# A change to a kernel

A Trainium2 kernel in raw Bass. Each change is traced through the code before it is run; then its result is given, and at the end why.

## The inputs

From the reference program:

~~~python
kernel_name = 'mk_xattn_seq_d4_seqx_r8_687a22'
~~~

The reference program's inputs, by name, type and shape:

~~~text
x: float32 [4, 256, 256]
ctx_2048: float32 [4, 64, 256]
mask_BxS2_ik0: int32 [4, 64]
mask_BxS2_bf1: bool [4, 64]
L0_xattn_q_w: float32 [256, 256]
L0_xattn_q_b: float32 [256]
L0_xattn_kv_w: float32 [256, 512]
L0_xattn_kv_b: float32 [512]
L0_xattn_out_w: float32 [256, 256]
L0_xattn_out_b: float32 [256]
L0_xattn_postnorm_w: float32 [256]
L0_xattn_mlp_w1: float32 [256, 1024]
L0_xattn_mlp_b1: float32 [1024]
L0_xattn_mlp_w2: float32 [1024, 256]
L0_xattn_mlp_b2: float32 [256]
L1_xattn_ln1_scale: float32 [256]
L1_xattn_ln1_offset: float32 [256]
L1_xattn_wq1: float32 [256, 2048]
L1_xattn_bq1: float32 [2048]
L1_xattn_wk1: float32 [256, 2048]
L1_xattn_bk1: float32 [2048]
L1_xattn_wv1: float32 [256, 2048]
L1_xattn_bv1: float32 [2048]
L1_xattn_wo1: float32 [2048, 256]
L1_xattn_bo1: float32 [256]
L1_xattn_bias_k1: float32 [1, 1, 16, 128]
L1_xattn_bias_v1: float32 [1, 1, 16, 128]
L1_xattn_ln2_scale: float32 [256]
L1_xattn_ln2_offset: float32 [256]
L1_xattn_wq2: float32 [256, 2048]
L1_xattn_bq2: float32 [2048]
L1_xattn_wk2: float32 [256, 2048]
L1_xattn_bk2: float32 [2048]
L1_xattn_wv2: float32 [256, 2048]
L1_xattn_bv2: float32 [2048]
L1_xattn_wo2: float32 [2048, 256]
L1_xattn_bo2: float32 [256]
L1_xattn_bias_k2: float32 [1, 1, 16, 128]
L1_xattn_bias_v2: float32 [1, 1, 16, 128]
L1_xattn_ln_mlp_scale: float32 [256]
L1_xattn_ln_mlp_offset: float32 [256]
L1_xattn_w_fc1: float32 [256, 1024]
L1_xattn_b_fc1: float32 [1024]
L1_xattn_w_fc2: float32 [1024, 256]
L1_xattn_b_fc2: float32 [256]
L2_xattn_ln1_w: float32 [256]
L2_xattn_ln1_b: float32 [256]
L2_xattn_q_w: float32 [256, 256]
L2_xattn_q_b: float32 [256]
L2_xattn_k_w: float32 [256, 256]
L2_xattn_k_b: float32 [256]
L2_xattn_v_w: float32 [256, 256]
L2_xattn_v_b: float32 [256]
L2_xattn_cproj_w: float32 [256, 256]
L2_xattn_cproj_b: float32 [256]
L2_xattn_ln2_w: float32 [256]
L2_xattn_ln2_b: float32 [256]
L2_xattn_fc_w: float32 [256, 1024]
L2_xattn_fc_b: float32 [1024]
L2_xattn_proj_w: float32 [1024, 256]
L2_xattn_proj_b: float32 [256]
L3_xattn_ln1_scale: float32 [256]
L3_xattn_ln1_offset: float32 [256]
L3_xattn_wq1: float32 [256, 2048]
L3_xattn_bq1: float32 [2048]
L3_xattn_wk1: float32 [256, 2048]
L3_xattn_bk1: float32 [2048]
L3_xattn_wv1: float32 [256, 2048]
L3_xattn_bv1: float32 [2048]
L3_xattn_wo1: float32 [2048, 256]
L3_xattn_bo1: float32 [256]
L3_xattn_bias_k1: float32 [1, 1, 16, 128]
L3_xattn_bias_v1: float32 [1, 1, 16, 128]
L3_xattn_ln2_scale: float32 [256]
L3_xattn_ln2_offset: float32 [256]
L3_xattn_wq2: float32 [256, 2048]
L3_xattn_bq2: float32 [2048]
L3_xattn_wk2: float32 [256, 2048]
L3_xattn_bk2: float32 [2048]
L3_xattn_wv2: float32 [256, 2048]
L3_xattn_bv2: float32 [2048]
L3_xattn_wo2: float32 [2048, 256]
L3_xattn_bo2: float32 [256]
L3_xattn_bias_k2: float32 [1, 1, 16, 128]
L3_xattn_bias_v2: float32 [1, 1, 16, 128]
L3_xattn_ln_mlp_scale: float32 [256]
L3_xattn_ln_mlp_offset: float32 [256]
L3_xattn_w_fc1: float32 [256, 1024]
L3_xattn_b_fc1: float32 [1024]
L3_xattn_w_fc2: float32 [1024, 256]
L3_xattn_b_fc2: float32 [256]
~~~

## The kernel

This version passes the check below. Parts that the changes do not touch are left out, as marked.

~~~python
import numpy as np
from contextlib import ExitStack
import concourse.bass as bass
from concourse import mybir
F32 = mybir.dt.float32
F32R = mybir.dt.float32r
I32 = mybir.dt.int32
U8 = mybir.dt.uint8
ACT = mybir.ActivationFunctionType
ALU = mybir.AluOpType
AX = mybir.AxisListType
P = 128
D = 256
DH = D // P
B = 4
S = 256
C = 64
TOK = B * S
TILES = TOK // P
H = 16
PAIRS = H // 2
HD = 16
# ... lines 23 to 25 left out
KEYS0 = S + C
VO = HD + 1
MASKED = -1.0e30
# ... lines 29 to 31 left out
COLS = {}
def _col(name, n):
    COLS[name] = (sum(w for _, w in COLS.values()), n)
for _l, _i in ATTN:
    _col(f"{_l}_bq{_i}", 2 * H)
    for _v in ("bk", "bv", "bias_k"):
        _col(f"{_l}_{_v}{_i}", H)
    _col(f"{_l}_ln{_i}_scale", DH)
    _col(f"{_l}_ln{_i}_offset", DH)
for _l in ("L1", "L3"):
# ... lines 42 to 52 stand in the diff
_col("L2_ln1_w", DH)
_col("L2_ln1_b", DH)
_col("L2_q_b", 4)
_col("L2_k_b", 4)
_col("L2_v_b", DH)
_col("L2_ln2_w", DH)
_col("L2_ln2_b", DH)
_col("L2_fc_b", FT)
_col("zero", DH)
# ... lines 62 to 79 left out
def build(nc, t):
    ctx = ExitStack()
    with ctx:
        def sb(name, shape, dt=F32):
            return ctx.enter_context(nc.sbuf_tensor(name, shape, dt))
# ... lines 85 to 91 stand in the diff
        ident = sb("ident", [P, P])
        perm = sb("perm", [VO, VO])
        ones = sb("ones", [2, P])
# ... lines 95 to 117 stand in the diff
        Ab = sb("Ab", [P, DH, 2, H])
        cb = sb("cb", [2, 2, PAIRS, 4, C], F32R)
        cbb = sb("cbb", [2, 2, H], F32R)
        cb_round = sb("cb_round", [2, B * C + 1], F32R)
# ... lines 122 to 147 left out
        qT2 = arena[:, 4096:5120].rearrange("p (k m n) -> p k m n", k=2, m=4)
        on = arena[:, 5120:5632].rearrange("p (k n) -> p k n", k=2)
        oT = sb("oT", [P, 2, DH, P])
        hid = arena[:, 0:4096].rearrange("p (k f n) -> p k f n", k=2, f=FT)
        ps = ctx.enter_context(nc.psum_tensor("ps", [P, 8, 512], F32))
# ... lines 153 to 159 stand in the diff
        in_ring = [sem(f"in_ring{i}") for i in range(RING)]
        stored = sem("stored")
        pool_set = sem("pool_set")
        consts_ready = sem("consts_ready")
        mask_ready = sem("mask_ready")
        ones_ready = sem("ones_ready")
        xb_ready = sem("xb_ready")
        proj_ps = sem("proj_ps")
        proj_act = sem("proj_act")
        proj_dve = sem("proj_dve")
        s0_ps = sem("s0_ps")
# ... lines 171 to 178 stand in the diff
        t0_ps = sem("t0_ps")
        pt0_act = sem("pt0_act")
        pt0_dve = sem("pt0_dve")
        kv_ps = sem("kv_ps")
# ... lines 183 to 209 left out
        rows_done = sem("rows_done")
# ... lines 211 to 215 left out
        oT_ready = sem("oT_ready")
# ... lines 217 to 225 left out
        def col(name, i=0, n=1):
            at = COLS[name][0] + i
            return cols[:, at:at + n]
# ... lines 229 to 241 left out
        NJ = len(JOBS)
        NJ0 = NJ - 8
        def act_jobs(n):
            return (n + 1) // 2
        OUT0 = 2 * PAIRS + 4
        block = ctx.enter_context(nc.Block())
# ... lines 248 to 261 stand in the diff
            sp.dma_start(brow[:, :, :], t["brow"]).then_inc(in_w0, 16)
            def load_mlp(l):
                if l > 0:
                    sp.wait_ge(rows_done, rows_before(f"M{l - 1}") + B)
                sp.dma_start(w1[:, :, :], t["w1"][l]).then_inc(in_mlp, 16)
                sp.dma_start(w2[:, :, :], t["w2"][l]).then_inc(in_mlp, 16)
            def load_keys(a):
                if a > 0:
                    sp.wait_ge(vwb_ps, 2 * a - 1)
                sp.dma_start(bvz[:, :, :], t["bvz"][a]).then_inc(in_bv, 16)
                for h in range(H):
                    n = a * H + h
                    if n >= RING:
                        sp.wait_ge(head_used, n - RING + 1)
                    sp.dma_start(ring[:, n % RING, :], t["heads"][a, h]).then_inc(in_ring[n % RING], 16)
# ... lines 277 to 280 left out
            sp.wait_ge(head_used, 2 * H)
            sp.dma_start(wp2, t["wp2"]).then_inc(in_l2, 16)
            sp.dma_start(vw2, t["vw2"]).then_inc(in_l2, 16)
            load_mlp(2)
            sp.wait_ge(rows_done, rows_before("M2"))
# ... lines 286 to 288 left out
            for b in range(B):
                sp.wait_ge(rows_done, rows_before("M3") + b + 1)
                sp.dma_start(t["out"][b], x[:, 2 * b:2 * b + 2, :]).then_inc(stored, 16)
            sp.wait_ge(stored, 16 * B)
        @block.gpsimd
        def _(pool):
# ... lines 295 to 297 left out
            g.memset(ones[:, :], 1.0).then_inc(pool_set, 1)
            g.memset(e16[:, :], 0.0).then_inc(pool_set, 1)
            g.memset(e16q[:, :], 0.0).then_inc(pool_set, 1)
            g.memset(e48[:, :], 0.0).then_inc(pool_set, 1)
# ... lines 302 to 314 left out
            g.memset(e16[:, HD:VO], 1.0).then_inc(pool_set, 1)
            g.memset(e16q[:, :].rearrange("p (q r) -> p q r", q=4)[:, :, HD:HD + 1], 1.0).then_inc(pool_set, 1)
            g.memset(e48[:, :].rearrange("p (q r) -> p q r", q=2)[:, :, 48:49], 1.0).then_inc(pool_set, 1)
            pool.wait_ge(pool_set, 16)
            g.memset(VC[0:C, :, :, 0, HD:VO], 1.0).then_inc(pool_set, 1)
            pool.wait_ge(pool_set, 17)
            g.memset(VC[C:P, :, :, 1, HD:VO], 1.0).then_inc(pool_set, 1)
            pool.wait_ge(pool_set, 18)
            g.memset(neg_half[:, :], -0.5).then_inc(consts_ready, 1)
# ... lines 324 to 359 stand in the diff
                g.tensor_tensor(rstd[:, k, 0:width], var[:, k, 0:width], neg_half[:, 0:width], ALU.pow)\
                    .then_inc(rstd_ready, 1)
            def first_norms(a):
                power(f"T{a}", 0, 1)
                power(f"T{a}", 1, 1)
            def tokens(a):
                for n in range(TILES):
                    k = n % 2
                    if n + 2 < TILES:
                        power(f"T{a}", n + 2, 1)
                    pool.wait_ge(rinv_ready, 8 * a + n + 1)
                    pm = prob[:, k, 0:H // 2 * C].rearrange("p (h c) -> p h c", c=C)
                    g.tensor_tensor(pm, pm, rinv[:, k, 0:H // 2].unsqueeze(2).broadcast_to([P, H // 2, C]), ALU.mult)
                    pb = prob[:, k, H * C:H * C + H]
                    g.tensor_tensor(pb, pb, rinv[:, k, :], ALU.mult).then_inc(p_ready, 1)
# ... lines 375 to 413 left out
        def _(pe):
            mm = nc.tensor.matmul
            def project(lo, hi):
                for n in range(lo, hi):
                    kind, l, i, j = JOBS[n]
                    if n >= 7:
                        pe.wait_ge(proj_act if (n - 7) % 2 == 0 else proj_dve, (n - 7) // 2 + 1)
                    o = ps[:, n % 7, :]
                    if kind == "kc":
# ... lines 423 to 429 stand in the diff
                            m = mm(o[:, 0:D], ctxD[:, d, i, :], w[:, d, :], start=(d == 0), stop=(d == 1))
                        m.then_inc(proj_ps, 1)
                    else:
                        rows = kinT[:, :, i // 2, C + (i % 2) * P:C + (i % 2 + 1) * P]
                        for d in range(DH):
# ... lines 435 to 457 stand in the diff
                    pe.wait_ge(kq_ready, 2 * pair + 2)
                    if n >= 2:
                        pe.wait_ge(p0_ready, n - 1)
                    for e in range(2):
                        j = 2 * u + e
                        q = KQ[C * e:C * e + C, pair % 3, 1, u * P:(u + 1) * P]
                        kc = KQ[C * e:C * e + C, pair % 3, 0, 0:C]
                        lat = KQ[C * e:C * e + C, pair % 3, 0, C:KEYS0]
                        if e == 0:
                            mm(ps[:, j, 0:S], q, lat, start=True, stop=True)
                            mm(ps[:, j, S:KEYS0], q, kc, start=True, stop=True)
                        else:
                            last = mm(ps[:, j, 0:KEYS0], q, KQ[C * e:C * e + C, pair % 3, 0, :], start=True, stop=True)
                    last.then_inc(s0_ps, 1)
# ... lines 472 to 480 left out
                def values(n):
                    pair, b, r, u = pair_of(n)
# ... lines 483 to 488 left out
                    mm(o, pT[:, k, 2, :], VC[:, b, r, :, :].rearrange("p e c -> p (e c)"), start=True, stop=False)
                    for e in range(2):
                        for v in range(2):
                            last = mm(o[:, e * VO:(e + 1) * VO], pT[:, k, 3 * e + v, :], V0[:, 2 * b + v, 2 * r + e, :],
                                      start=False, stop=(e == 1 and v == 1))
                    last.then_inc(pv0_ps, 1)
                def output_turn(g):
                    pe.wait_ge(pv0_used, 2 * PAIRS * (g // 2 + 1))
                    for d in range(DH):
                        last = nc.tensor.transpose(ps[:, 7, d * P:(d + 1) * P], on0[:, g, d * P:(d + 1) * P], ident[:, :])
# ... lines 499 to 536 stand in the diff
                    output(g)
            def heads_kv(a, h):
                n = a * H + h
# ... lines 540 to 544 left out
                for d in range(DH):
                    mm(ps[:, k, 0:B * C], w[:, d * P:(d + 1) * P], ctxT[:, 0, d, :], start=(d == 0), stop=(d == 1))
                for d in range(DH):
                    last = mm(ps[:, k, 256:512], w[:, 256 + d * P:256 + (d + 1) * P], ctxT[:, h % 2, d, :],
# ... lines 549 to 558 left out
            def keys(a, seq):
                l, i = ATTN[a]
                def products(h):
# ... lines 562 to 569 left out
                    mm(ps[0:2, 4, 0:B * C + 1], col(f"{l}_bq{i}", 2 * h, 2), KT[:, k, :], start=True, stop=True).then_inc(a_ps, 1)
                    pe.wait_ge(v_ready, n + 1)
                    if h == 0:
                        pe.wait_ge(rows_done, rows_before(f"T{a}"))
# ... lines 574 to 582 left out
                    mm(ps[0:VO, 7, 0:D], bvz[:, h, :], w[:, 768:1024], start=(h == 0), stop=False).then_inc(head_used, 1)
# ... lines 584 to 591 left out
                mm(ps[0:VO, 7, 0:D], e16[:, :], bo[:, a, :], start=False, stop=True).then_inc(vwb_ps, 1)
            def tokens(a, seq):
                base = seq * TILES
                pe.wait_ge(a_ready, H * (a + 1))
                pe.wait_ge(ones_ready, 1)
                def odd_bias_rows():
# ... lines 598 to 600 left out
                    mm(ps[0:VO, 6, 0:D], perm[:, :], VWb[:, 0, :], start=True, stop=True).then_inc(vwb_ps, 1)
                def scores(g):
# ... lines 603 to 606 left out
                    for half in range(2):
# ... lines 608 to 610 left out
                        cols_of = slice(4 * half, 4 * half + 4)
# ... lines 612 to 622 left out
                    mm(ps[:, 2, 0:H], ones_r[:, :], cbb[:, b % 2, :], start=False, stop=True).then_inc(s_ps, 1)
# ... lines 624 to 635 left out
                def output(g):
                    n, k, b = base + g, g % 2, g // 2
                    pe.wait_ge(pT_act, n + 1)
                    pe.wait_ge(pT_dve, 8 * a + g + 1)
                    if g == 0:
                        pe.wait_ge(vwb_ready, 2 * a + 2)
                    if g >= 1:
                        pe.wait_ge(rows_done, rows_before(f"T{a}") + g)
                    for c in range(PAIRS):
                        mm(ps[:, 6, 0:D], pT[:, k, c, :], VW[:, b, c, :], start=(c == 0), stop=False)
                    mm(ps[:, 6, 0:D], pT[0:VO, k, 8, :], VWb[:, b % 2, :], start=False, stop=True).then_inc(o_ps, 1)
# ... lines 647 to 661 left out
            def attend2(seq):
                base = seq * TILES
                pe.wait_ge(rows_done, rows_before("L2"))
                pe.wait_ge(in_l2, 32)
                project(NJ0, NJ)
                pe.wait_ge(proj_act, act_jobs(NJ))
                pe.wait_ge(proj_dve, NJ // 2)
# ... lines 669 to 693 left out
                def values(g):
                    n, k, b = base + g, g % 2, g // 2
                    pe.wait_ge(pT_act, n + 1)
                    for r in range(PAIRS):
                        at = 256 + r % 4 * 2 * VO
# ... lines 699 to 701 left out
                def output(g):
                    pe.wait_ge(oT_ready, TILES + g + 1)
                    for d in range(DH):
                        last = mm(ps[:, 3, 256:512], oT[:, g % 2, d, :], vw2[:, 1, d, :], start=(d == 0), stop=(d == 1))
                    last.then_inc(o_ps, 1)
                def turns(gz, go):
                    if 1 <= gz <= TILES:
                        pe.wait_ge(h_ready, base + gz)
                    if 1 <= go <= TILES:
                        pe.wait_ge(oT_ready, TILES + go)
# ... lines 712 to 726 left out
                for i in range(TILES + 3):
# ... lines 728 to 731 left out
                    if i >= 4:
                        pe.wait_ge(rows_done, rows_before("L2") + i - 3)
# ... lines 734 to 745 left out
            def mlp(l):
# ... lines 747 to 768 left out
                def down(b):
                    k = b % 2
                    pe.wait_ge(hid_ready, (base + b + 1) * FT)
                    if b >= 1:
                        pe.wait_ge(rows_done, rows_before(f"M{l}") + b)
                    for u in range(2):
                        for f in range(FT):
                            last = mm(ps[:, 5 + u, 0:D], hid[:, k, f, u * P:(u + 1) * P], w2[:, f, :],
# ... lines 777 to 779 left out
                pe.wait_ge(rows_done, rows_before(f"M{l}"))
                for i in range(B + 1):
                    if i < B:
                        up(i)
                    elif l % 2 == 0:
                        pe.wait_ge(hid_ready, (base + B - 1) * FT + 4)
                        heads_kv(l, 0)
                        heads_kv(l, 1)
                    if i + 1 < B:
# ... lines 789 to 798 stand in the diff
            tokens(0, 0)
            keys(1, 1)
            tokens(1, 1)
# ... lines 802 to 809 left out
        def job_out(eng, copy, n):
            kind, l, i, j = JOBS[n]
            o = ps[:, n % 7, :]
            pre = "L0" if l == 0 else "L2"
            if kind == "kc":
                return copy(KC[:, i, :], o[:, 0:B * C], col(f"{pre}_k_b", i))
            if kind == "v0":
                return copy(V0[:, i, :, 0:HD], o[:, 0:D].rearrange("p (h c) -> p h c", h=H), None)
            ov = o[:, 0:D].rearrange("p (r e c) -> p r e c", r=PAIRS, e=2)
            copy(VC[0:C, i, :, 0, 0:HD], ov[0:C, :, 0, :], None)
            return copy(VC[C:P, i, :, 1, 0:HD], ov[C:P, :, 1, :], None)
        @block.scalar
        def _(act):
            a_ = nc.scalar.activation
            def copy(out, in_, bias):
# ... lines 825 to 843 stand in the diff
                    act.wait_ge(t0_ps, n - 1)
                for e in range(2):
                    j = 2 * (n % 2) + e
                    last = a_(prob[:, n % 2, e * KEYS0:(e + 1) * KEYS0], ps[:, j, 0:KEYS0], ACT.Exp,
                              bias=nb[:, n % 2, 1, e:e + 1], scale=1.0 / HD)
                last.then_inc(p0_ready, 1)
            def copy0(n):
# ... lines 851 to 854 left out
                a_(pT[:, k, 3:5, :], ps[:, 5, 0:2 * P].rearrange("p (c n) -> p c n", c=2), ACT.Copy).then_inc(pt0_act, 1)
            def turned_o(n, bias, at):
                k = n % 2
                act.wait_ge(oT_ps, n + 1)
                for d in range(DH):
# ... lines 860 to 869 stand in the diff
                if 2 <= i < N + 2:
# ... lines 871 to 876 stand in the diff
                k = n % 2
                act.wait_ge(zT_ps, n + 1)
                for d in range(DH):
                    last = a_(hT[:, k, d, 0:P], ps[:, bank, d * P:(d + 1) * P], ACT.Identity,
                              scale=col(scale, d), bias=col(offset, d))
                last.then_inc(h_ready, 1)
            def mlp(l, scale, offset, bias, gelu):
                base = l * B
                def turned(b):
                    k = b % 2
                    act.wait_ge(zmT_ps, base + b + 1)
                    for d in range(DH):
                        last = a_(hT[:, k, d, :], ps[:, 4, d * 256:(d + 1) * 256], ACT.Identity,
                                  scale=col(scale, d), bias=col(offset, d))
                    last.then_inc(hm_ready, 1)
                turned(0)
                for b in range(B):
                    if b >= 2:
                        act.wait_ge(f2_ps, base + b - 1)
                    for f in range(FT):
                        if f % 2 == 0:
                            act.wait_ge(f1_ps, (base + b) * FT + f + 2)
                        a_(hid[:, b % 2, f, :], ps[:, f // 2, (f % 2) * 256:(f % 2 + 1) * 256], gelu,
                           bias=col(bias, f)).then_inc(hid_ready, 1)
# ... lines 901 to 924 left out
            def tokens(a, seq):
                base = seq * TILES
                l, i = ATTN[a]
                for g in range(TILES + 1):
                    if g >= 1:
                        n, k = base + g - 1, (g - 1) % 2
                        act.wait_ge(pT_ps, n + 1)
                        a_(pT[:, k, 0:4, :], ps[:, 3, :].rearrange("p (c n) -> p c n", c=4), ACT.Copy).then_inc(pT_act, 1)
                    if g + 1 < TILES:
                        scaled(base + g + 1, f"{l}_ln{i}_scale", f"{l}_ln{i}_offset")
                    if g < TILES:
                        n, k = base + g, g % 2
                        act.wait_ge(sub_half, 8 * a + g + 1)
                        a_(prob[:, k, 0:HALF], prob[:, k, 0:HALF], ACT.Exp, scale=float(HK) ** -0.5).then_inc(e_half, 1)
# ... lines 939 to 941 left out
            def attend2(seq):
                base = seq * TILES
                for n in range(NJ0, NJ, 2):
                    act.wait_ge(proj_ps, n + 1)
                    job_out(act, copy, n).then_inc(proj_act, 1)
# ... lines 947 to 981 left out
        def _(dve):
            v = nc.vector
            steps = [0]
            def link(ins):
                steps[0] += 1
                ins.then_inc(dve_step, 1)
                dve.wait_ge(dve_step, steps[0])
            def copy(out, in_, bias):
# ... lines 990 to 1005 stand in the diff
                    dve.wait_ge(p0_ready, n - 1)
                j = 2 * (n % 2)
                link(v.tensor_reduce(nb[:, n % 2, 0, :], ps[:, j:j + 2, 0:KEYS0], AX.X, ALU.max))
                v.tensor_scalar(nb[:, n % 2, 1, :], nb[:, n % 2, 0, :], -1.0 / HD, None, ALU.mult).then_inc(nb_ready, 1)
# ... lines 1010 to 1015 left out
            def normal0(n):
                pair, k = n // 2, n % 2
                b, r = pair // PAIRS, pair % PAIRS
                dve.wait_ge(pv0_ps, n + 1)
                o = ps[:, 6, 0:2 * VO].rearrange("p (h c) -> p h c", h=2)
                link(v.reciprocal(rinv[:, k, 0:2], o[:, :, HD]))
                v.tensor_tensor(on0[:, 2 * b + k, 2 * HD * r:2 * HD * (r + 1)].rearrange("p (h c) -> p h c", h=2),
                                o[:, :, 0:HD], rinv[:, k, 0:2].unsqueeze(2).broadcast_to([P, 2, HD]), ALU.mult)\
                    .then_inc(pv0_used, 1)
            def rows0(g):
                dve.wait_ge(o_ps, g + 1)
                dve.wait_ge(xb_ready, g + 1)
                v.tensor_tensor(x0[:, g, :], ps[:, 7, 256:512], x0[:, g, :], ALU.add).then_inc(rows_done, 1)
            N = TILES * PAIRS
            for i in range(N + 4):
                if i < N:
                    max0(i)
                if i >= 4:
# ... lines 1034 to 1039 stand in the diff
                if rms:
                    link(v.tensor_tensor_reduce(sq[:, :], src, src, 1.0 / D, 0.0, ALU.mult, ALU.add, mv[:, k, u, 1:2]))
                else:
                    link(v.bn_stats(stat[:, k, u, :], src))
                    link(v.bn_aggr(mv[:, k, u, :], stat[:, k, u, :]))
                return v.tensor_scalar(var[:, k, u:u + 1], mv[:, k, u, 1:2], 1e-6 if rms else 1e-5, None, ALU.add)
            def normalise(dst, src, k, u, rms):
                if rms:
                    return v.tensor_scalar(dst, src, rstd[:, k, u:u + 1], None, ALU.mult)
                return v.tensor_scalar(dst, src, mv[:, k, u, 0:1], rstd[:, k, u:u + 1], ALU.subtract, ALU.mult)
            def mlp_spread(l, b):
                src, rms = (x0, True) if l == 0 else (x, False)
# ... lines 1052 to 1063 left out
            def mlp(l):
                base = l * B
                dve.wait_ge(rows_done, rows_before(f"M{l}"))
                mlp_spread(l, 1)
                mlp_z(l, 1)
                for b in range(B):
# ... lines 1070 to 1072 left out
                    if l == 1 and b == B - 1:
                        dve.wait_ge(zmT_ps, base + B)
                        dve.wait_ge(rows_done, rows_before("M1") + B // 2 + 1)
# ... lines 1076 to 1078 left out
                    v.tensor_tensor(x[:, 2 * b:2 * b + 2, :], ps[:, 5:7, 0:D], x[:, 2 * b:2 * b + 2, :], ALU.add)\
                        .then_inc(rows_done, 1)
# ... lines 1081 to 1087 left out
            def keys(a, seq):
                dve.wait_ge(rows_done, rows_before(f"T{a}"))
# ... lines 1090 to 1092 left out
                for h in range(H):
# ... lines 1094 to 1102 left out
                    def parts(dst, lo, hi, fold):
                        return v.scalar_tensor_tensor(dst, fold(ps[0:2, 4, lo:hi]), cols[0:2, CBP:CBP + 1],
                                                      fold(cb_round[:, lo:hi].bitcast(F32)), ALU.mult, ALU.add)
# ... lines 1106 to 1108 left out
                    for e in range(2):
                        at = h ^ e
# ... lines 1111 to 1126 left out
            def tokens(a, seq):
                base = seq * TILES
                for g in range(TILES + 1):
# ... lines 1130 to 1133 left out
                    if g == TILES and a % 2 == 1:
                        dve.wait_ge(rows_done, rows_before(f"T{a}") + 2)
# ... lines 1136 to 1147 left out
                    if g < TILES:
# ... lines 1149 to 1157 left out
                        v.tensor_tensor(pm[0], main[0], of(mx2, 0), ALU.subtract).then_inc(sub_half, 1)
                        v.tensor_tensor(pm[1], main[1], of(mx2, 1), ALU.subtract)
                        v.tensor_tensor(pb, ps[:, 2, 0:H], mx2[:, k, :], ALU.subtract).then_inc(s_used, 1)
# ... lines 1161 to 1170 left out
                        v.tensor_tensor(pm[1], pm[1], of(rinv, 1), ALU.mult).then_inc(p_half, 1)
                    if g >= 1:
                        dve.wait_ge(o_ps, TILES + base + g)
                        v.tensor_tensor(x[:, g - 1, :], ps[:, 6, 0:D], x[:, g - 1, :], ALU.add).then_inc(rows_done, 1)
            def attend2(seq):
                base = seq * TILES
                dve.wait_ge(rows_done, rows_before("L2"))
                for n in range(NJ0 + 1, NJ, 2):
                    dve.wait_ge(proj_ps, n + 1)
                    job_out(dve, copy, n).then_inc(proj_dve, 1)
# ... lines 1181 to 1185 left out
                def values(g):
# ... lines 1187 to 1191 left out
                    v.tensor_tensor(on[:, k, :].rearrange("p (q h c) -> p q h c", q=2, h=PAIRS), o[:, :, :, 0:HD],
                                    rk.unsqueeze(3).broadcast_to([P, 2, PAIRS, HD]), ALU.mult).then_inc(on_ready, 1)
                tile_z("L2", base + 2, 2)
                queries(0)
                for i in range(TILES + 3):
# ... lines 1197 to 1208 left out
                    if i == TILES:
                        dve.wait_ge(rows_done, rows_before("L2") + 2)
# ... lines 1211 to 1213 left out
                    if i >= 3:
# ... lines 1215 to 1217 left out
                        v.tensor_tensor(x[:, g, :], ps[:, 3, 256:512], x[:, g, :], ALU.add).then_inc(rows_done, 1)
# ... lines 1219 to 1225 left out
            dve.wait_ge(rows_done, 2)
# ... lines 1227 to 1242 left out
            mlp(3)
def _halves(w):
    return np.ascontiguousarray(np.asarray(w).reshape(-1, P, w.shape[-1]).transpose(1, 0, 2))
def _padded(w):
# ... lines 1247 to 1264 stand in the diff
    out[:, HD] = row16
    return out.reshape(4, P).T
def _layout(i):
    i = {k.replace("_xattn_", "_"): np.asarray(v) for k, v in i.items()}
    f = np.float32
    kvw = i["L0_kv_w"].reshape(D, D, 2)
    kvb = i["L0_kv_b"].reshape(D, 2)
    kin = np.concatenate([i["ctx_2048"], i["x"]], axis=1)
    kinT = _halves(np.ascontiguousarray(kin.reshape(B * KEYS0, D).T)).reshape(P, DH, B, KEYS0)
    cT = np.ascontiguousarray(i["ctx_2048"].reshape(B * C, D).T)
    cTs = np.ascontiguousarray(cT.reshape(D, 2, 2, C)[:, :, ::-1].reshape(D, B * C))
    cD = np.repeat(cT.reshape(D, B, 1, C), 2, axis=2).reshape(D, B * 2 * C)
    cols = np.zeros((P, NCOLS), f)
    for name, (at, n) in COLS.items():
        if name == "zero":
            continue
# ... lines 1281 to 1296 stand in the diff
            v = _padded_bias(i[name], 1.0)
        elif name == "L2_k_b":
            v = _padded_bias(i[name], 0.0)
        else:
            v = i[name].reshape(n, P).T
        cols[:, at:at + n] = v
    brow = np.stack([i[r] for r in ROWS])
    heads = np.zeros((4, H, P, WIDTH), f)
    bvz = np.zeros((4, P, H, VO), f)
    for a, (l, k) in enumerate(ATTN):
        wk = i[f"{l}_wk{k}"].reshape(DH, P, H, HK).transpose(2, 1, 0, 3).reshape(H, P, D)
        wv = i[f"{l}_wv{k}"].reshape(DH, P, H, HK).transpose(2, 1, 0, 3).reshape(H, P, D)
        wqT = i[f"{l}_wq{k}"].T.reshape(H, HK, D)
        wo = i[f"{l}_wo{k}"].reshape(H, HK, D)
        heads[a] = np.concatenate([wk, wv, wqT, wo], axis=2)
        bv = i[f"{l}_bias_v{k}"].reshape(H, HK)
        for h in range(H):
            bvz[a, :, h, h] = bv[h]
    return {
        "ctxT": np.stack([_halves(cT), _halves(cTs)], axis=1),
        "ctxD": _halves(cD).reshape(P, DH, B, 2 * C),
        "kinT": kinT,
        "x": np.ascontiguousarray(i["x"].reshape(TILES, P, D).transpose(1, 0, 2)),
        "cols": cols,
# ... lines 1321 to 1328 stand in the diff
        "vw2": np.stack([_halves(i["L2_v_w"]), _halves(i["L2_cproj_w"])], axis=1),
        "brow": brow,
        "w1": np.stack([_halves(i[k]) for k in ("L0_mlp_w1", "L1_w_fc1", "L2_fc_w", "L3_w_fc1")]),
        "w2": np.stack([_halves(i[k]) for k in ("L0_mlp_w2", "L1_w_fc2", "L2_proj_w", "L3_w_fc2")]),
# ... lines 1333 to 1335 left out
def kernel(**inputs):
    import concourse.bacc as bacc
    from concourse.bass_utils import run_bass_kernel_spmd
    nc = bacc.Bacc("TRN2", target_bir_lowering=False, num_devices=1)
    arrays, t = {}, {}
    for name, a in _layout(inputs).items():
# ... lines 1342 to 1347 stand in the diff
    build(nc, t)
    r = run_bass_kernel_spmd(nc, [arrays], core_ids=[0])
    return r.results[0]["out_0_dram"]
~~~

## The check

Each version is built for the chip and then run in the instruction-level simulator with its race detector on. The run must end, and the outputs must be finite and agree with the reference within bounds. A version can fail by a data race, a semaphore race, a deadlock, NaN or inf, wrong values, a read of memory that it has not written, or a refusal by the build. The simulator fills memory that was never written with NaN and refuses most reads of bytes that still belong to an earlier tile.

## Change 1, to the kernel above

~~~diff
--- before.py
+++ after.py
@@ -42,11 +42,10 @@
     _col(f"{_l}_ln_mlp_scale", DH)
     _col(f"{_l}_ln_mlp_offset", DH)
     _col(f"{_l}_b_fc1", FT)
-_col("L0_q_b", PAIRS)
-_col("L0_k_b", PAIRS)
+_col("L0_q_b", DH)
+_col("L0_k_b", DH)
 _col("cb_parts", 2)
-_col("q_parts", 2)
-_col("k_parts", 2)
+_col("row48", 1)
 _col("L0_v_b", DH)
 _col("L0_postnorm_w", DH)
 _col("L0_mlp_b1", FT)
@@ -85,7 +84,6 @@
         def sem(name):
             return ctx.enter_context(nc.semaphore(name))
         x = sb("x", [P, TILES, D])
-        x0 = sb("x0", [P, TILES, D])
         ctxT = sb("ctxT", [P, 2, DH, B * C])
         cols = sb("cols", [P, NCOLS])
         brow = sb("brow", [P, len(ROWS), D])
@@ -95,23 +93,25 @@
         ones_r = sb("ones_r", [2, P], F32R)
         e16 = sb("e16", [1, VO])
         e16q = sb("e16q", [1, P])
-        e48 = sb("e48", [1, P])
-        mask_i = sb("mask_i", [1, B * C], I32)
+        e48 = sb("e48", [P, P])
+        mask_i = sb("mask_i", [P, B * C], I32)
         mask_u = sb("mask_u", [1, B * C], U8)
-        mask = sb("mask", [1, 2, B * C])
+        mask = sb("mask", [P, 2, B * C])
         arena = sb("arena", [P, 16384])
         A = arena[:, 0:8192].rearrange("p (d g r s k) -> p d g r s k", d=DH, g=2, r=PAIRS, s=4)
         VW = arena[:, 8192:16384].rearrange("p (b r n) -> p b r n", b=B, r=PAIRS)
         on0 = arena[:, 0:2048].rearrange("p (t n) -> p t n", t=TILES)
         kinT = arena[:, 2048:4608].rearrange("p (d b n) -> p d b n", d=DH, b=B)
-        ws0 = arena[:, 4608:8704].rearrange("p (d w r n) -> p d w r n", d=DH, w=2, r=PAIRS)
+        w0 = arena[:, 4608:5632].rearrange("p (w d n) -> p w d n", w=2, d=DH)
         V0 = arena[:, 8704:8704 + TILES * H * VO].rearrange("p (t h c) -> p t h c", t=TILES, h=H)
         vw0 = arena[:, 10880:10880 + DH * D].rearrange("p (d n) -> p d n", d=DH)
         ow0 = arena[:, 11392:11392 + DH * D].rearrange("p (d n) -> p d n", d=DH)
+        copies_f = arena[:, 11904:12416].rearrange("p (w c n) -> p w c n", w=2, c=2)
+        x0 = arena[:, 12416:14464].rearrange("p (t n) -> p t n", t=TILES)
+        HL = sb("HL", [P, DH, 2, KEYS0 + S], F32R)
+        copies = sb("copies", [P, 2, 2, P], F32R)
         KQ = sb("KQ", [P, 3, 2, KEYS0], F32R)
         kq_full = sb("kq_full", [P, 2, KEYS0])
-        kq_round = sb("kq_round", [P, 2, KEYS0], F32R)
-        kq_rest = sb("kq_rest", [P, 2, KEYS0])
         KC = arena[:, 5632:6656].rearrange("p (m n) -> p m n", m=4)
         VC = sb("VC", [P, B, PAIRS, 2, VO])
         ctxD = sb("ctxD", [P, DH, B, 2 * C])
@@ -153,7 +153,7 @@
         in_vec = sem("in_vec")
         in_act = sem("in_act")
         in_w0 = sem("in_w0")
-        in_ws = sem("in_ws")
+        in_base = sem("in_base")
         in_mlp = sem("in_mlp")
         in_bv = sem("in_bv")
         in_l2 = sem("in_l2")
@@ -171,8 +171,11 @@
         nb_ready = sem("nb_ready")
         p0_ready = sem("p0_ready")
         kq_ps = sem("kq_ps")
-        kq_copied = sem("kq_copied")
-        kq_step = sem("kq_step")
+        base_ps = sem("base_ps")
+        base_copied = sem("base_copied")
+        hl_step = sem("hl_step")
+        hl_ready = sem("hl_ready")
+        copies_ready = sem("copies_ready")
         kq_ready = sem("kq_ready")
         pv0_ps = sem("pv0_ps")
         pv0_used = sem("pv0_used")
@@ -248,14 +251,16 @@
         MLPS = {"M0": ("L0", 0), "M1": ("L1", 1), "M2": ("L2", 2), "M3": ("L3", 3)}
         @block.sync
         def _(sp):
-            sp.dma_start(ctxD[:, :, :, :], t["ctxD"]).then_inc(in_act, 16)
-            sp.dma_start(kinT, t["kinT"]).then_inc(in_act, 16)
-            sp.dma_start(vw0, t["vw0"]).then_inc(in_act, 16)
+            sp.dma_start(w0, t["w0"]).then_inc(in_base, 16)
+            sp.dma_start(kinT[:, :, 0, :], t["kinT"][:, :, 0, :]).then_inc(in_base, 16)
             sp.dma_start(cols[:, :], t["cols"]).then_inc(in_vec, 16)
+            sp.dma_start(copies_f, t["copies"]).then_inc(in_vec, 16)
             sp.dma_start(mask_i[:, :], t["mask_i"]).then_inc(in_vec, 16)
             sp.dma_start(mask_u[:, :], t["mask_u"]).then_inc(in_vec, 16)
             sp.dma_start(bo[:, :, :], t["bo"]).then_inc(in_vec, 16)
-            sp.dma_start(ws0, t["ws0"]).then_inc(in_ws, 16)
+            sp.dma_start(vw0, t["vw0"]).then_inc(in_act, 16)
+            sp.dma_start(ctxD[:, :, :, :], t["ctxD"]).then_inc(in_act, 16)
+            sp.dma_start(kinT[:, :, 1:B, :], t["kinT"][:, :, 1:B, :]).then_inc(in_act, 16)
             sp.dma_start(ctxT[:, :, :, :], t["ctxT"]).then_inc(in_w0, 16)
             sp.dma_start(ow0, t["ow0"]).then_inc(in_w0, 16)
             sp.dma_start(x[:, :, :], t["x"]).then_inc(in_w0, 16)
@@ -324,36 +329,19 @@
             pool.wait_ge(consts_ready, 1)
             def add_row(dst, n, name):
                 g.tensor_tensor(dst[:, n, :], x[:, n, :], brow[:, ROWS.index(name), :], ALU.add).then_inc(xb_ready, 1)
-            pool.wait_ge(in_vec, 64)
+            pool.wait_ge(in_vec, 80)
             def keys(a, heads):
                 for h in heads:
                     n = a * H + h
                     if n >= 2:
                         pool.wait_ge(a_ps, n - 1)
                     else:
-                        pool.wait_ge(in_vec, 64)
+                        pool.wait_ge(in_vec, 80)
                     l, i = ATTN[a]
                     g.tensor_copy(KT[:, n % 2, B * C:B * C + 1], col(f"{l}_bias_k{i}", h)).then_inc(kb_ready, 1)
-            def parts(n):
-                pair, w, k = n // 2, n % 2, n % 2
-                width = S if w else KEYS0
-                pat = "q_parts" if w else "k_parts"
-                full = kq_full[:, k, 0:width]
-                pool.wait_ge(kq_copied, n + 1)
-                g.tensor_scalar(kq_round[:, k, 0:width], full, col(pat, 1), None, ALU.mult).then_inc(kq_step, 1)
-                g.tensor_scalar(kq_rest[:, k, 0:width], full, col(pat, 0), None, ALU.mult).then_inc(kq_step, 1)
-                pool.wait_ge(kq_step, 2 * n + 2)
-                if pair >= 3:
-                    pool.wait_ge(s0_ps, 2 * (pair - 3) + 2)
-                g.tensor_tensor(KQ[:, pair % 3, w, 0:width], kq_rest[:, k, 0:width],
-                                kq_round[:, k, 0:width].bitcast(F32), ALU.add).then_inc(kq_ready, 1)
-            for n in range(4):
-                parts(n)
             pool.wait_ge(in_w0, 16 * 4)
             for n in range(TILES):
                 add_row(x0, n, "L0_out_b")
-            for n in range(4, 2 * B * PAIRS):
-                parts(n)
             def power(phase, i, width):
                 n, k = norms_before(phase) + i, i % 2
                 pool.wait_ge(var_ready, n + 1)
@@ -423,7 +411,7 @@
                         for d in range(DH):
                             mm(o[:, 0:B * C], wp2[:, d, 512 + i * P:512 + (i + 1) * P], ctxT[:, 0, d, :],
                                start=(d == 0), stop=False)
-                        mm(o[:, 0:B * C], e16q[:, :], mask[:, l, :], start=False, stop=True).then_inc(proj_ps, 1)
+                        mm(o[:, 0:B * C], e16q[:, :], mask[0:1, l, :], start=False, stop=True).then_inc(proj_ps, 1)
                     elif kind == "vc":
                         w = vw0 if l == 0 else vw2[:, 0, :, :]
                         for d in range(DH):
@@ -435,23 +423,29 @@
                             m = mm(o[:, 0:D], rows[:, d, :], vw0[:, d, :], start=(d == 0), stop=(d == 1))
                         m.then_inc(proj_ps, 1)
             def attend0():
-                pe.wait_ge(in_ws, 16)
                 N = TILES * PAIRS
                 def pair_of(n):
                     return n // 2, n // 2 // PAIRS, (n // 2) % PAIRS, n % 2
+                def base(t):
+                    b, m, w = t // 4, t // 2 % 2, t % 2
+                    width = S if w else KEYS0
+                    for d in range(DH):
+                        last = mm(ps[:, 7, 0:width], w0[:, w, d, m * P:(m + 1) * P], kinT[:, d, b, KEYS0 - width:KEYS0],
+                                  start=(d == 0), stop=(d == 1))
+                    last.then_inc(base_ps, 1)
                 def spread(n):
                     pair, w = n // 2, n % 2
                     b, r = pair // PAIRS, pair % PAIRS
-                    if n >= 1:
-                        pe.wait_ge(kq_copied, n)
-                    for d in range(DH):
-                        if w == 0:
-                            mm(ps[:, 7, 0:KEYS0], ws0[:, d, 1, r, :], kinT[:, d, b, :], start=(d == 0), stop=False)
-                        else:
-                            last = mm(ps[:, 7, 0:S], ws0[:, d, 0, r, :], kinT[:, d, b, C:KEYS0],
-                                      start=(d == 0), stop=(d == 1))
+                    m, at = r // 4, slice(32 * (r % 4), 32 * (r % 4) + 32)
+                    cols_of = slice(KEYS0, KEYS0 + S) if w else slice(0, KEYS0)
+                    width = S if w else KEYS0
+                    pe.wait_ge(hl_ready, 4 * b + 2 * m + w + 1)
+                    for c in range(2):
+                        last = mm(ps[:, 7, 0:width], copies[at, w, c, :], HL[at, m, c, cols_of],
+                                  start=(c == 0), stop=(c == 1 and w == 1))
                     if w == 0:
-                        last = mm(ps[:, 7, 0:C], e48[:, :], mask[:, 0, b * C:(b + 1) * C], start=False, stop=True)
+                        one = slice(at.start, at.start + 1)
+                        last = mm(ps[:, 7, 0:C], e48[one, :], mask[one, 0, b * C:(b + 1) * C], start=False, stop=True)
                     last.then_inc(kq_ps, 1)
                 def scores(n):
                     pair, b, r, u = pair_of(n)
@@ -499,38 +493,59 @@
                     last.then_inc(oT_ps, 1)
                 def output(g):
                     k = g % 2
+                    if g == 0:
+                        pe.wait_ge(in_w0, 16 * 4)
                     pe.wait_ge(oT_ready, g + 1)
                     for d in range(DH):
                         last = mm(ps[:, 7, 256:512], oT[:, k, d, :], ow0[:, d, :], start=(d == 0), stop=(d == 1))
                     last.then_inc(o_ps, 1)
+                def bank7_read(i):
+                    step, b = i % (2 * PAIRS), (i - OUT0) // (2 * PAIRS)
+                    if i >= OUT0 and step in (4, 6):
+                        pe.wait_ge(oT_ready, 2 * b + (step - 4) // 2 + 1)
+                    elif i >= OUT0 and step in (5, 7):
+                        pe.wait_ge(rows_done, 2 * b + (step - 4) // 2 + 1)
+                    elif 8 <= step < 12 and i // (2 * PAIRS) + 1 < B:
+                        pe.wait_ge(base_copied, 4 * (i // (2 * PAIRS) + 1) + step - 8 + 1)
+                    else:
+                        pe.wait_ge(kq_ready, i + 5)
+                for t in range(4):
+                    if t >= 1:
+                        pe.wait_ge(base_copied, t)
+                    base(t)
+                    if t == 0:
+                        pe.wait_ge(in_act, 16 * 3)
+                        pe.wait_ge(consts_ready, 1)
+                        pe.wait_ge(mask_ready, 1)
+                        pe.wait_ge(copies_ready, 1)
+                    project(3 * t, 3 * t + 3)
+                pe.wait_ge(base_copied, 4)
                 for n in range(4):
+                    if n >= 1:
+                        pe.wait_ge(kq_ready, n)
                     spread(n)
                 pe.wait_ge(proj_act, act_jobs(NJ0))
                 pe.wait_ge(proj_dve, NJ0 // 2)
                 for i in range(N + 3):
                     if i < N:
                         scores(i)
-                    if i + 4 < 2 * B * PAIRS:
-                        if i >= OUT0 and (i - OUT0) % (2 * PAIRS) in (2, 4):
-                            g = 2 * ((i - OUT0) // (2 * PAIRS)) + (i - OUT0) % (2 * PAIRS) // 2 - 1
-                            pe.wait_ge(rows_done, g + 1)
-                        if i >= OUT0 and (i - OUT0) % (2 * PAIRS) in (1, 3):
-                            g = 2 * ((i - OUT0) // (2 * PAIRS)) + (i - OUT0) % (2 * PAIRS) // 2
-                            pe.wait_ge(oT_ready, g + 1)
+                    if i + 4 < N:
+                        if i == 0:
+                            pe.wait_ge(kq_ready, 4)
+                        else:
+                            bank7_read(i - 1)
                         spread(i + 4)
                     if 2 <= i < N + 2:
                         turn(i - 2)
                     if i >= 3:
                         values(i - 3)
-                    if i >= OUT0 and i < N:
-                        step = (i - OUT0) % (2 * PAIRS)
-                        g = 2 * ((i - OUT0) // (2 * PAIRS)) + step // 2
-                        if step in (0, 2):
-                            pe.wait_ge(kq_copied, min(i + 5, 2 * B * PAIRS))
-                            output_turn(g)
-                        if step in (1, 3):
-                            pe.wait_ge(kq_copied, min(i + 5, 2 * B * PAIRS))
-                            output(g)
+                    step, b = i % (2 * PAIRS), (i - OUT0) // (2 * PAIRS)
+                    if i >= OUT0 and 4 <= step < 8:
+                        pe.wait_ge(kq_ready, i + 5)
+                        (output_turn if step % 2 == 0 else output)(2 * b + (step - 4) // 2)
+                    if 8 <= step < 12 and i // (2 * PAIRS) + 1 < B:
+                        pe.wait_ge(kq_ready, i + 5)
+                        base(4 * (i // (2 * PAIRS) + 1) + step - 8)
                 for g in (TILES - 2, TILES - 1):
                     pe.wait_ge(rows_done, g)
                     output_turn(g)
@@ -789,10 +804,7 @@
                         turn(i + 1)
                     if i >= 1:
                         down(i - 1)
-            pe.wait_ge(in_act, 16 * 3)
-            pe.wait_ge(consts_ready, 1)
-            pe.wait_ge(mask_ready, 1)
-            project(0, NJ0)
+            pe.wait_ge(in_base, 32)
             attend0()
             mlp(0)
             keys(0, 0)
@@ -825,19 +837,23 @@
                 if bias is None:
                     return a_(out, in_, ACT.Copy)
                 return a_(out, in_, ACT.Identity, bias=bias)
-            act.wait_ge(in_vec, 64)
-            act.wait_ge(consts_ready, 1)
-            for n in range(0, NJ0, 2):
-                act.wait_ge(proj_ps, n + 1)
-                job_out(act, copy, n).then_inc(proj_act, 1)
+            act.wait_ge(in_vec, 80)
+            def base0(t):
+                m, w = t // 2 % 2, t % 2
+                width = S if w else KEYS0
+                act.wait_ge(base_ps, t + 1)
+                if t >= 2:
+                    act.wait_ge(hl_ready, t - 1)
+                a_(kq_full[:, t % 2, 0:width], ps[:, 7, 0:width], ACT.Identity,
+                   bias=col("L0_q_b" if w else "L0_k_b", m)).then_inc(base_copied, 1)
             def spread0(n):
                 pair, w = n // 2, n % 2
                 width = S if w else KEYS0
                 act.wait_ge(kq_ps, n + 1)
-                if n >= 2:
-                    act.wait_ge(kq_ready, n - 1)
-                a_(kq_full[:, n % 2, 0:width], ps[:, 7, 0:width], ACT.Identity,
-                   bias=col("L0_q_b" if w else "L0_k_b", pair % PAIRS)).then_inc(kq_copied, 1)
+                if pair >= 3:
+                    act.wait_ge(s0_ps, 2 * (pair - 3) + 2)
+                a_(KQ[:, pair % 3, w, 0:width], ps[:, 7, 0:width], ACT.Identity,
+                   bias=col("row48") if w else col("zero")).then_inc(kq_ready, 1)
             def exp0(n):
                 act.wait_ge(nb_ready, n + 1)
                 if n >= 2:
@@ -860,10 +876,18 @@
                     last = a_(oT[:, k, d, :], ps[:, 7, at + d * P:at + (d + 1) * P], ACT.Identity, bias=col(bias, d))
                 last.then_inc(oT_ready, 1)
             N = TILES * PAIRS
+            for t in range(4):
+                base0(t)
+                if t == 0:
+                    act.wait_ge(consts_ready, 1)
+                for n in range(3 * t, 3 * t + 3):
+                    if n % 2 == 0:
+                        act.wait_ge(proj_ps, n + 1)
+                        job_out(act, copy, n).then_inc(proj_act, 1)
             for n in range(4):
                 spread0(n)
             for i in range(N + 3):
-                if i + 4 < 2 * B * PAIRS:
+                if i + 4 < N:
                     spread0(i + 4)
                 if i < N:
                     exp0(i)
@@ -871,6 +895,9 @@
                     copy0(i - 2)
                 if OUT0 <= i < N and (i - OUT0) % (2 * PAIRS) in (0, 2):
                     turned_o(2 * ((i - OUT0) // (2 * PAIRS)) + (i - OUT0) % (2 * PAIRS) // 2, "L0_v_b", 0)
+                step, b = i % (2 * PAIRS), i // (2 * PAIRS) + 1
+                if 8 <= step < 12 and b < B:
+                    base0(4 * b + step - 8)
             turned_o(TILES - 2, "L0_v_b", 0)
             turned_o(TILES - 1, "L0_v_b", 0)
             def scaled(n, scale, offset, bank=7):
@@ -990,16 +1017,32 @@
                 if bias is None:
                     return v.tensor_copy(out, in_)
                 return v.tensor_scalar(out, in_, bias, None, ALU.add)
-            dve.wait_ge(in_vec, 64)
+            dve.wait_ge(in_vec, 80)
+            v.tensor_copy(copies[:, :, :, :], copies_f).then_inc(copies_ready, 1)
             link(v.tensor_copy(mask[:, 0, :], mask_i[:, :]))
             link(v.tensor_scalar(mask[:, 0, :], mask[:, 0, :], 0.0, MASKED, ALU.is_equal, ALU.mult))
-            link(v.tensor_copy(mask[:, 1, :], mask_u[:, :]))
-            v.tensor_scalar(mask[:, 1, :], mask[:, 1, :], 0.0, MASKED, ALU.is_equal, ALU.mult).then_inc(mask_ready, 1)
-            dve.wait_ge(consts_ready, 1)
-            v.tensor_copy(ones_r[:, :], ones[:, :]).then_inc(ones_ready, 1)
-            for n in range(1, NJ0, 2):
-                dve.wait_ge(proj_ps, n + 1)
-                job_out(dve, copy, n).then_inc(proj_dve, 1)
+            link(v.tensor_copy(mask[0:1, 1, :], mask_u[:, :]))
+            v.tensor_scalar(mask[0:1, 1, :], mask[0:1, 1, :], 0.0, MASKED, ALU.is_equal, ALU.mult).then_inc(mask_ready, 1)
+            def split0(t):
+                b, m, w = t // 4, t // 2 % 2, t % 2
+                width = S if w else KEYS0
+                at = slice(KEYS0, KEYS0 + S) if w else slice(0, KEYS0)
+                dve.wait_ge(base_copied, t + 1)
+                if b >= 1:
+                    dve.wait_ge(kq_ps, 2 * (PAIRS * (b - 1) + 4 * m + 3) + w + 1)
+                full = kq_full[:, t % 2, 0:width]
+                v.tensor_copy(HL[:, m, 0, at], full).then_inc(hl_step, 1)
+                dve.wait_ge(hl_step, t + 1)
+                v.tensor_tensor(HL[:, m, 1, at], full, HL[:, m, 0, at].bitcast(F32), ALU.subtract).then_inc(hl_ready, 1)
+            for t in range(4):
+                split0(t)
+                if t == 0:
+                    dve.wait_ge(consts_ready, 1)
+                    v.tensor_copy(ones_r[:, :], ones[:, :]).then_inc(ones_ready, 1)
+                for n in range(3 * t, 3 * t + 3):
+                    if n % 2 == 1:
+                        dve.wait_ge(proj_ps, n + 1)
+                        job_out(dve, copy, n).then_inc(proj_dve, 1)
             def max0(n):
                 dve.wait_ge(s0_ps, n + 1)
                 if n >= 2:
@@ -1034,6 +1077,9 @@
                     normal0(i - 4)
                 if 2 <= i < N + 2:
                     copy0(i - 2)
+                step, b = (i - 1) % (2 * PAIRS), (i - 1) // (2 * PAIRS) + 1
+                if 8 <= step < 12 and b < B:
+                    split0(4 * b + step - 8)
                 if OUT0 <= i < N and (i - OUT0) % (2 * PAIRS) in (1, 3):
                     rows0(2 * ((i - OUT0) // (2 * PAIRS)) + (i - OUT0) % (2 * PAIRS) // 2)
             def spread(src, k, u, rms):
@@ -1247,18 +1293,14 @@
     out = np.zeros((w.shape[0], H, 32), w.dtype)
     out[:, :, :HD] = w.reshape(w.shape[0], H, HD)
     return out.reshape(w.shape[0], H * 32)
-def _spread(w):
-    out = np.zeros((w.shape[0], H, 4, HD), w.dtype)
-    out[:, :, :3] = w.reshape(w.shape[0], H, 1, HD)
-    return out.reshape(w.shape[0], H * 4 * HD)
-def _spread_bias(v, row48):
-    out = np.zeros((H, 4, HD), v.dtype)
-    out[:, :3] = v.reshape(H, 1, HD)
-    out[:, 3, 0] = row48
-    return out.reshape(PAIRS, P).T
-def _parts(blocks):
-    one = np.repeat([(1.0, -1.0) if b == "L" else (0.0, 1.0) for b in blocks], HD, axis=0)
-    return np.tile(one, (2, 1)).astype(np.float32)
+def _copies():
+    out = np.zeros((4, 2, HD, 2, 2, 2, 4, HD), np.float32)
+    for w, blocks in enumerate(("HLH", "HHL")):
+        for j, part in enumerate(blocks):
+            for e in range(2):
+                for c in range(HD):
+                    out[:, e, c, w, "HL".index(part), e, j, c] = 1.0
+    return out.reshape(P, 2, 2, P)
 def _padded_bias(v, row16):
     out = np.zeros((H, 32), v.dtype)
     out[:, :HD] = v.reshape(H, HD)
@@ -1281,16 +1323,13 @@
         if name == "cb_parts":
             v = np.zeros((P, 2), f)
             v[0:2] = ((0.0, 1.0), (1.0, -1.0))
-        elif name == "q_parts":
-            v = _parts("HHLH")
-        elif name == "k_parts":
-            v = _parts("HLHH")
+        elif name == "row48":
+            v = np.zeros((P, 1), f)
+            v[48::C] = 1.0
         elif "_bq" in name:
             v = np.repeat(i[name].reshape(H, P), 2, axis=0).T
         elif name == "L0_k_b":
-            v = _spread_bias(kvb[:, 0], 0.0)
-        elif name == "L0_q_b":
-            v = _spread_bias(i[name], 1.0)
+            v = kvb[:, 0].reshape(n, P).T
         elif name == "L0_v_b":
             v = kvb[:, 1].reshape(n, P).T
         elif name == "L2_q_b":
@@ -1321,8 +1360,8 @@
         "mask_i": i["mask_BxS2_ik0"].reshape(1, B * C),
         "mask_u": np.ascontiguousarray(i["mask_BxS2_bf1"]).view(np.uint8).reshape(1, B * C),
         "bo": np.stack([i[f"{l}_bo{k}"] for l, k in ATTN])[None],
-        "ws0": np.stack([_halves(_spread(i["L0_q_w"])), _halves(_spread(kvw[:, :, 0]))], axis=2)
-        .reshape(P, DH, 2, PAIRS, P),
+        "w0": np.stack([_halves(np.ascontiguousarray(kvw[:, :, 0])), _halves(i["L0_q_w"])], axis=1),
+        "copies": _copies(),
         "vw0": _halves(np.ascontiguousarray(kvw[:, :, 1])),
         "ow0": _halves(i["L0_out_w"]),
         "wp2": _halves(np.concatenate([_padded(i["L2_q_w"]), _padded(i["L2_k_w"])], axis=1)),
@@ -1342,6 +1381,7 @@
         a = np.ascontiguousarray(a)
         arrays[f"in_{name}_dram"] = a
         t[name] = nc.dram_tensor(f"in_{name}_dram", a.shape, mybir.dt.from_np(a.dtype), kind="ExternalInput").ap()
+    t["mask_i"] = t["mask_i"].broadcast_to([P, B * C])
     t["brow"] = t["brow"].unsqueeze(0).broadcast_to([P, len(ROWS), D])
     out = nc.dram_tensor("out_0_dram", (B, S, D), F32, kind="ExternalOutput").ap()
     t["out"] = [out[b].rearrange("(u p) n -> p u n", p=P) for b in range(B)]
~~~

### Trace

1. Hunks in order.
- Columns: `L0_q_b`, `L0_k_b` go from 8 to 2 wide; `q_parts`, `k_parts` go, `row48` comes.
- Buffers: `x0` moves into `arena`; `e48`, `mask_i`, `mask` get 128 partitions; `ws0` becomes `w0`; `copies_f`, `HL`, `copies` come; `kq_round`, `kq_rest` go.
- Semaphores: `in_ws`, `kq_copied`, `kq_step` go; `in_base`, `base_ps`, `base_copied`, `hl_step`, `hl_ready`, `copies_ready` come.
- Sync: new DMA order, `in_vec` totals 80. Pool: `parts` is gone.
- PE: `base` and a new `spread` in bank 7, `bank7_read`, interleaved `project`.
- ACT: `base0`, and `spread0` writes `KQ`. DVE: `copies`, `split0`.
- Host: `_copies`, `row48`, `w0`, broadcast `mask_i`.

2. Arena ranges. `on0` 0:2048, `kinT` 2048:4608 (2·4·320 = 2560), `w0` 4608:5632 (1024), `KC` 5632:6656, `V0` 8704:10880, `vw0` to 11392, `ow0` to 11904, `copies_f` to 12416 (512), `x0` to 14464 (2048), under 16384. No overlap within phase 0. Per-partition bytes: HL 9216 + copies 2048 against x0 8192 + the two kq buffers 5120, a net fall.

3. Is `x0` overwritten by `VW` while still live? `hid` is 0:4096, clear of it. VW products follow `if h == 0: pe.wait_ge(rows_done, rows_before(f"T{a}"))`, and DVE `keys` waits on the same count, after MLP 0 has consumed x0. The copies into VW are in lines left out; the printed gates stand before them.

4. DMA counts. `in_vec`: cols, copies, mask_i, mask_u, bo = 5·16 = 80. `in_base`: 2·16 = 32. `in_act`: vw0, ctxD, kinT rest = 48. `in_w0`: ctxT, ow0, x, brow = 64. Every wait asks for the full total, which matches the Trainium skill's DMA rule that only the full count means landed data. base(0) reads w0 and kinT b=0 only; the projections follow `in_act` 48. `ow0` is first read in output(0), after the added `in_w0` wait.

5. Host layout. Row of `_copies` is 32·group + 16e + c; spread takes `at` = 32·(r%4), m = r//4, so pair r's heads 2r and 2r+1 sit there. Output column is 64e + 16j + c. For w=0 "HLH" and w=1 "HHL" reproduce the first three blocks of the old patterns. Row 48 of each half: q gets 1 from `v[48::C] = 1.0` (48 and 112), k gets the mask through e48, whose ones are columns 48 and 112. Rows 49 to 63 are zero. w0 index 0 is k, 1 is q, and `kinT[:, d, b, KEYS0 - width:KEYS0]` gives 320 or the last 256. Biases are added in `base0` before the split. Values agree.

6. Precision. hi is rounded to F32R, lo = full − hi is rounded to F32R, each output row selects one of them times 1.0, and the F32R result goes to KQ. This gives the same numbers as the old Pool path.

7. Operand legality. spread has K=32 at partitions 0/32/64/96, M=128, N ≤ 320; the mask matmul has K=1 at the same start. The Trainium skill's TensorE page allows starts 0/32/64/96. Could different row tiles write bank 7 at once, which that page's PSUM companion calls a collision? Inside one spread all three matmuls use one row group; between spreads stands a `kq_ready` wait. Scores use row tiles 0 and 64 in separate banks. DVE's two SBUF inputs both start in quadrant 0. Pool touches no PSUM.

8. Prologue. JOBS is partly unseen; 8 v0 + 4 vc = 12 fits project(3t, 3t+3) and NJ0 = NJ−8. PE: base(0), jobs 0-2, wait base_copied 1, base(1), jobs 3-5, base(2), jobs 6-8, base(3), jobs 9-11. ACT: base0(0), jobs 0, 2, base0(1), job 4, base0(2) needing hl_ready 1, jobs 6, 8, base0(3), job 10. DVE: split0(0), job 1, split0(1), jobs 3, 5, split0(2), job 7, split0(3), jobs 9, 11. PE job 7 needs proj_act 1, job 8 proj_dve 1, job 11 proj_act 3 (job 4): all behind issued work. mask_ready and copies_ready precede split0(0) on DVE. No cycle. Bank 7 at spread(0) follows base_copied 4, and the projection banks are evacuated before scores.

9. Main loop, i=0 to 2. scores(0) needs kq_ready 2; wait 4; spread(4). ACT i=0 takes spread0(4) before exp0(0): present. i=1 calls bank7_read(0), kq_ready 5, which is spread(4). i=2: n=6, pair 3, ACT waits s0_ps 2, given by scores(1). The KQ ring of 3 is protected.

10. Bases at i=8 to 12. PE 8: spread(12), then kq_ready 13, base(4). ACT 8: spread0(12), exp0, copy0(6), base0(4) with hl_ready 3. PE 9: base_copied 5, spread(13), turn(7), base(5). DVE 9: split0(4) waits kq_ps 7, i.e. spread(6), the last reader of HL m=0 k. PE 11 needs base_copied 7, from ACT 10's base0(6), which needs hl_ready 5 from DVE 9; DVE 9 needs only PE 9's turn(7). DVE 11 split0(6) waits kq_ps 15, spread(14) at PE 10. DVE 12 waits kq_ps 16, spread(15) at PE 11. PE 12: base_copied 8, spread(16) waits hl_ready 5. Both the order and the indices hold.

11. Outputs at i=20 to 24. PE 20: kq_ready 25, output_turn(0), pv0_used 16 from DVE 19. ACT 20 did spread0(24) first, then turned_o(0). PE 21: oT_ready 1, spread(25), kq_ready 26, output(0). PE 22: rows_done 1, from DVE 21's rows0(0), which waits only on work through PE 21. PE 22 turns tile 1, PE 23 waits oT_ready 2 and outputs, PE 24 waits rows_done 2, then spread(28), kq_ready 29, base(8). Each bank-7 user is read before the next.

12. Tail. i=52 to 55 serve tiles 4 and 5 with kq_ready 57 to 60. The last spread is 63 at i=59; bases stop since 56//16+1 = 4. scores(62) waits kq_ready 64, so bank 7 is free for tile 6 after rows_done 6. ACT bases end at t=15 (i=43), DVE at i=44.

13. Same-engine hazards. HL hi is read by the subtract after `dve.wait_ge(hl_step, t + 1)`. kq_full[t%2] reuse waits hl_ready t−1, i.e. split0(t−2). Each new semaphore has a single incrementing engine, and the new waits name running counts in order. Loop variable `t` shadows the dict only inside the PE, ACT and DVE functions, which never index it in printed lines.

14. NaN risk: HL is written on all 128 partitions, both m, both parts; e48 is memset over all partitions; plane 0 of `mask` is filled everywhere from the broadcast `mask_i`, and plane 1 is written and read only on partition 0 in the printed code.

15. Weighing: no fault was found. The riskiest new access is the rewrite of HL for the next batch while older spreads read it, closed by `dve.wait_ge(kq_ps, 2 * (PAIRS * (b - 1) + 4 * m + 3) + w + 1)`. Some doubt stays over the builder's view of operands at partition 96. The forecast is a pass.

Verdict before the run: it passes the check (chance of passing: 81 in 100).

### Result

The version passed the check.

## Why change 1 passed

A near version failed with a data race:

~~~text
RaceCondition: Single-core race (core 0)
READ(arena) without proper synchronization with prior op WRITE(arena) that updates in_w0 to 32, but this READ only waited on in_w0 >= 0. The prior op is SDMA packets on HWDGE queue of SP (qSPDynamicHW) engines 0,1,2,3,4,5,6,7,8,9,10,11,12,13,14,15 (#11 on engine 0).
Prior Instruction I-63 :  SP DMACopy out=[dt.float32@arena_set+11392:[[16384, 128], [1, 512]]] in=[dt.float32@in_ow0_dram_set:[[512, 128], [1, 512]]] queue=qSPDynamicHW mode=Copy oob_is_err=True cce_op=AluOpType.bypass single_packet=False ant_dge_precooked=True  update:S[in_w0]+=16
[cut]
~~~

From that version to this one:

~~~diff
--- before.py
+++ after.py
@@ -494,4 +494,6 @@
                 def output(g):
                     k = g % 2
+                    if g == 0:
+                        pe.wait_ge(in_w0, 16 * 4)
                     pe.wait_ge(oT_ready, g + 1)
                     for d in range(DH):
~~~

The easiest place to break is `ow0`, which `output(0)` on PE reads. Its DMA counts on `in_w0` with those of `ctxT`, `x` and `brow`.

In the kernel before the change, Pool ran `pool.wait_ge(in_w0, 16 * 4)` and then `parts(n)` for n from 4, whose `kq_ready` increments PE awaited in `scores`. PE was thereby ordered behind the `ow0` DMA long before `output(0)`.

Change 1 deletes `parts`, and ACT now raises `kq_ready` without having waited on `in_w0`. `oT_ready` carries no such order either. `xb_ready` does, but DVE first waits for it in `rows0`, after `output` has read `ow0`.

What holds is the new pair `if g == 0:` and `pe.wait_ge(in_w0, 16 * 4)` in `output`. The near version differs by exactly these two lines. Its message names I-63, the SP DMA to `arena` at 11392 from `in_ow0_dram`, which brings `in_w0` to 32, and a read that "only waited on in_w0 >= 0". The part naming the reader is cut; it is likely the matmul on `ow0[:, d, :]`.

The deciding rule comes from the message. The DMA skill page agrees: only the full count shows that the data has landed.

The trace in hindsight. The forecast was right. Step 4 decided it: "`ow0` is first read in output(0), after the added `in_w0` wait." It did not say that the removed Pool `parts` had carried this order before. Recounting gives the same numbers: 80, 32, 48 and 64 for the DMA totals, `kq_ps` 7, 15 and 16 for the splits, `pv0_used` 16 for tile 0, and `kq_ready` 57 to 60 in the tail. Step 8 rested on the partly unseen JOBS table, and step 3 on left-out copies into VW. The pass settles for the checker the doubt in step 15 about operands at partition 96 and the reuse of HL. It settles neither on a chip (not run).

To carry over. When a change deletes a block on one engine whose semaphore another engine awaited, list every DMA that block had waited for. Then find, for each reader on the other engine, a wait that still covers that DMA before its first read.
